# Graph attention scores: one exponential per tile from a bent logit row, and edge counts summed by TensorE straight from the nibble planes

A Trainium2 kernel in raw Bass, reviewed for correctness before it was run.

## The reference

~~~python
import numpy as np
import jax
import jax.numpy as jnp
def _softmax(x, axis=-1):
    return jax.nn.softmax(x, axis=axis)
def _gelu(x):
    return jax.nn.gelu(x, approximate=True)
def _silu(x):
    return jax.nn.silu(x)
def _sigmoid(x):
    return jax.nn.sigmoid(x)
def _layernorm(x, axis=-1, eps=1e-05):
    m = jnp.mean(x, axis=axis, keepdims=True)
    v = jnp.var(x, axis=axis, keepdims=True)
    return (x - m) / jnp.sqrt(v + eps)
def _scatter_add(tgt, idx, src, axis=0):
    return tgt.at[idx].add(src)
def _segment_sum(src, seg, n):
    return jax.ops.segment_sum(src, seg, n)
kernel_name = 'mk_gnn_preln_d2_gnn_r32_62fa8a'
def setup_inputs(seed: int=0):
    np.random.seed(seed)
    _w = jnp.asarray
    def _rec_inputs():
        import jax
        import jax.numpy as jnp
        _gk = jax.random.key(seed)
        x = -8.776e-05 + 1 * jax.random.normal(jax.random.fold_in(_gk, 1), (1250, 128), jnp.float32)
        src = jax.random.randint(jax.random.fold_in(_gk, 2), (20000,), 0, 1250, jnp.int32)
        dst = jnp.minimum((1250 * jax.random.uniform(jax.random.fold_in(_gk, 3), (20000,)) ** 2.0).astype(jnp.int32), 39999)
        _o = jnp.argsort(dst, stable=True)
        src = src[_o]
        dst = dst[_o]
        edge_attr_4 = jax.random.uniform(jax.random.fold_in(_gk, 12), (20000, 4), jnp.float32, 0.0, 1)
        return (x, src, dst, edge_attr_4)
    x, src, dst, edge_attr_4 = _rec_inputs()
    def _L0_gnn_setup():
        import jax, jax.numpy as jnp
        import numpy as np
        N = 1250
        E = 20000
        D = 128
        ALPHA = 0.2
        key = jax.random.key(seed)
        ks = jax.random.split(key, 12)
        s = 1.0 / np.sqrt(D)
        return {'h': jax.random.normal(ks[0], (N, D), jnp.float32), 'src': jax.random.randint(ks[1], (E,), 0, N, jnp.int32), 'dst': jax.random.randint(ks[2], (E,), 0, N, jnp.int32), 'W': jax.random.normal(ks[3], (D, D), jnp.float32) * s, 'b_W': jnp.zeros((D,), jnp.float32), 'a_src': jax.random.normal(ks[4], (D,), jnp.float32) * s, 'a_dst': jax.random.normal(ks[5], (D,), jnp.float32) * s, 'a_b': jnp.zeros((1,), jnp.float32), 'res_W': jax.random.normal(ks[6], (D, D), jnp.float32) * s, 'res_b': jnp.zeros((D,), jnp.float32), 'Wi': jax.random.normal(ks[7], (3 * D, D), jnp.float32) * s, 'Wh_g': jax.random.normal(ks[8], (3 * D, D), jnp.float32) * s, 'bi': jnp.zeros((3 * D,), jnp.float32), 'bh': jnp.zeros((3 * D,), jnp.float32)}
    _L0_gnn_all = _L0_gnn_setup()
    _L0_gnn_in = {k: v for k, v in _L0_gnn_all.items() if k in ('W', 'b_W', 'a_src', 'a_dst', 'a_b', 'res_W', 'res_b', 'Wi', 'Wh_g', 'bi', 'bh')}
    del _L0_gnn_all
    def _L1_gnn_setup():
        import jax, jax.numpy as jnp
        import numpy as np
        N_NODES = 3125
        N_EDGES = 50000
        HIDDEN = 128
        N_ETYPES = 4
        N_STEPS = 4
        def _gru_cell(x, h, W_ih, W_hh, b_ih, b_hh):
            gi = x @ W_ih.T + b_ih
            gh = h @ W_hh.T + b_hh
            ir, iz, inn = jnp.split(gi, 3, axis=1)
            hr, hz, hn = jnp.split(gh, 3, axis=1)
            r = jax.nn.sigmoid(ir + hr)
            z = jax.nn.sigmoid(iz + hz)
            n = jnp.tanh(inn + r * hn)
            return (1.0 - z) * n + z * h
        key = jax.random.key(seed)
        ks = jax.random.split(key, 10)
        s = 1.0 / np.sqrt(HIDDEN)
        node_feat = jax.random.normal(ks[0], (N_NODES, HIDDEN), dtype=jnp.float32)
        edge_index = jax.random.randint(ks[1], (2, N_EDGES), 0, N_NODES)
        edge_feat = jax.random.uniform(ks[2], (N_EDGES, N_ETYPES), dtype=jnp.float32)
        W_edge = jax.random.uniform(ks[3], (N_ETYPES, HIDDEN, HIDDEN), minval=-s, maxval=s, dtype=jnp.float32)
        b_edge = jax.random.uniform(ks[4], (N_ETYPES, HIDDEN), minval=-s, maxval=s, dtype=jnp.float32)
        W_ih = jax.random.uniform(ks[5], (3 * HIDDEN, HIDDEN), minval=-s, maxval=s, dtype=jnp.float32)
        W_hh = jax.random.uniform(ks[6], (3 * HIDDEN, HIDDEN), minval=-s, maxval=s, dtype=jnp.float32)
        b_ih = jax.random.uniform(ks[7], (3 * HIDDEN,), minval=-s, maxval=s, dtype=jnp.float32)
        b_hh = jax.random.uniform(ks[8], (3 * HIDDEN,), minval=-s, maxval=s, dtype=jnp.float32)
        return {'node_feat': node_feat, 'edge_index': edge_index, 'edge_feat': edge_feat, 'W_edge': W_edge, 'b_edge': b_edge, 'W_ih': W_ih, 'W_hh': W_hh, 'b_ih': b_ih, 'b_hh': b_hh}
    _L1_gnn_all = _L1_gnn_setup()
    _L1_gnn_in = {k: v for k, v in _L1_gnn_all.items() if k in ('W_edge', 'b_edge', 'W_ih', 'W_hh', 'b_ih', 'b_hh')}
    del _L1_gnn_all
    return {'x': x, 'src': src, 'dst': dst, 'edge_attr_4': edge_attr_4, 'L0_gnn_W': _L0_gnn_in['W'], 'L0_gnn_b_W': _L0_gnn_in['b_W'], 'L0_gnn_a_src': _L0_gnn_in['a_src'], 'L0_gnn_a_dst': _L0_gnn_in['a_dst'], 'L0_gnn_a_b': _L0_gnn_in['a_b'], 'L0_gnn_res_W': _L0_gnn_in['res_W'], 'L0_gnn_res_b': _L0_gnn_in['res_b'], 'L0_gnn_Wi': _L0_gnn_in['Wi'], 'L0_gnn_Wh_g': _L0_gnn_in['Wh_g'], 'L0_gnn_bi': _L0_gnn_in['bi'], 'L0_gnn_bh': _L0_gnn_in['bh'], 'L1_gnn_W_edge': _L1_gnn_in['W_edge'], 'L1_gnn_b_edge': _L1_gnn_in['b_edge'], 'L1_gnn_W_ih': _L1_gnn_in['W_ih'], 'L1_gnn_W_hh': _L1_gnn_in['W_hh'], 'L1_gnn_b_ih': _L1_gnn_in['b_ih'], 'L1_gnn_b_hh': _L1_gnn_in['b_hh']}
def reference(x, src, dst, edge_attr_4, L0_gnn_W, L0_gnn_b_W, L0_gnn_a_src, L0_gnn_a_dst, L0_gnn_a_b, L0_gnn_res_W, L0_gnn_res_b, L0_gnn_Wi, L0_gnn_Wh_g, L0_gnn_bi, L0_gnn_bh, L1_gnn_W_edge, L1_gnn_b_edge, L1_gnn_W_ih, L1_gnn_W_hh, L1_gnn_b_ih, L1_gnn_b_hh):
    import jax
    import jax.numpy as jnp
    def _L0_gnn_ref(h, src, dst, W, b_W, a_src, a_dst, a_b, res_W, res_b, Wi, Wh_g, bi, bh):
        import jax, jax.numpy as jnp
        import numpy as np
        N = 1250
        E = 20000
        D = 128
        ALPHA = 0.2
        Wh = h @ W.T + b_W
        s_s = Wh @ a_src
        s_d = Wh @ a_dst
        e = jax.nn.leaky_relu(s_s[src] + s_d[dst] + a_b[0], ALPHA)
        m = jax.ops.segment_max(e, dst, num_segments=N)
        m = jnp.where(jnp.isfinite(m), m, 0.0)
        ex = jnp.exp(e - m[dst])
        denom = jax.ops.segment_sum(ex, dst, num_segments=N)
        attn = ex / jnp.where(denom > 0, denom, 1.0)[dst]
        h_prime = jax.ops.segment_sum(attn[:, None] * Wh[src], dst, num_segments=N)
        h_prime = h_prime + h @ res_W.T + res_b
        gi = h_prime @ Wi.T + bi
        gh = h @ Wh_g.T + bh
        i_r, i_z, i_n = jnp.split(gi, 3, axis=-1)
        h_r, h_z, h_n = jnp.split(gh, 3, axis=-1)
        r = jax.nn.sigmoid(i_r + h_r)
        z = jax.nn.sigmoid(i_z + h_z)
        n = jnp.tanh(i_n + r * h_n)
        return (1.0 - z) * n + z * h
    def _L1_gnn_ref(node_feat, edge_index, edge_feat, W_edge, b_edge, W_ih, W_hh, b_ih, b_hh):
        import jax, jax.numpy as jnp
        import numpy as np
        N_NODES = 3125
        N_EDGES = 50000
        HIDDEN = 128
        N_ETYPES = 4
        N_STEPS = 4
        def _gru_cell(x, h, W_ih, W_hh, b_ih, b_hh):
            gi = x @ W_ih.T + b_ih
            gh = h @ W_hh.T + b_hh
            ir, iz, inn = jnp.split(gi, 3, axis=1)
            hr, hz, hn = jnp.split(gh, 3, axis=1)
            r = jax.nn.sigmoid(ir + hr)
            z = jax.nn.sigmoid(iz + hz)
            n = jnp.tanh(inn + r * hn)
            return (1.0 - z) * n + z * h
        etypes = jnp.argmax(edge_feat, axis=1)
        src, dst = (edge_index[0], edge_index[1])
        N = node_feat.shape[0]
        h = node_feat
        for _ in range(N_STEPS):
            trans = jnp.einsum('nd,tod->tno', h, W_edge) + b_edge[:, None, :]
            msg = trans[etypes, src]
            a = jax.ops.segment_sum(msg, dst, num_segments=N)
            h = _gru_cell(a, h, W_ih, W_hh, b_ih, b_hh)
        return h
    edge_index = jnp.stack([src, dst])
    h = jnp.maximum(_layernorm(x, axis=-1), 0.0)
    x = x + _L0_gnn_ref(h, src, dst, L0_gnn_W, L0_gnn_b_W, L0_gnn_a_src, L0_gnn_a_dst, L0_gnn_a_b, L0_gnn_res_W, L0_gnn_res_b, L0_gnn_Wi, L0_gnn_Wh_g, L0_gnn_bi, L0_gnn_bh)
    h = jnp.maximum(_layernorm(x, axis=-1), 0.0)
    x = x + _L1_gnn_ref(h, edge_index, edge_attr_4, L1_gnn_W_edge, L1_gnn_b_edge, L1_gnn_W_ih, L1_gnn_W_hh, L1_gnn_b_ih, L1_gnn_b_hh)
    return x
_drawn_inputs = setup_inputs
def setup_inputs(seed=0):
    import zlib
    import numpy as np
    out = dict(_drawn_inputs(seed))
    spreads = {'L0_gnn_b_W': (0.0, 0.1),
     'L0_gnn_res_b': (0.0, 0.1),
     'L0_gnn_bi': (0.0, 0.1),
     'L0_gnn_bh': (0.0, 0.376)}
    factors = {'L0_gnn_a_src': 2.837, 'L0_gnn_a_dst': 7.617}
    for name, (base, spread) in spreads.items():
        noise = np.random.default_rng([zlib.crc32(name.encode()), seed]).standard_normal(out[name].shape)
        drawn = base * np.exp(spread * noise) if base else spread * noise
        out[name] = jnp.asarray(drawn.astype(out[name].dtype))
    for name, factor in factors.items():
        out[name] = (out[name] * factor).astype(out[name].dtype)
    return out
~~~

## The kernel before

This version passed the check below.

Parts that the change does not touch are left out, as marked.

~~~python
from contextlib import ExitStack
from collections import namedtuple
import numpy as np
import concourse.bass as bass
from concourse import mybir
ALU = mybir.AluOpType
ACT = mybir.ActivationFunctionType
AX = mybir.AxisListType
F32 = mybir.dt.float32
F16 = mybir.dt.float16
BF16 = mybir.dt.bfloat16
F8 = mybir.dt.float8e4
I32 = mybir.dt.int32
U16 = mybir.dt.uint16
P = 128
N = 1250
E = 20000
TYPES = 4
STEPS = 4
NT = -(-N // P)
NP = NT * P
LAST = N - (NT - 1) * P
ET = -(-E // P)
EFULL = E // P
EREST = E - EFULL * P
GROUP = 6
LANE_PART = 18
SIXTH = 10923
WIN = 64
NW = NP // WIN
ETP = -(-ET // GROUP) * GROUP
assert all((n * SIXTH) >> 16 == n // GROUP for n in range(2 * P))
SLOTS = NW * ETP
CELLS = NT * WIN
HALF = CELLS // 2
CH = 256
NCH = NP // CH
BASE = 16
ROOM = 22627.0
UNIT = 512.0
LOW_NIBBLES = 0x0F0F
READY = 8
SLOPE = 0.2
EPS = 1e-5
FAR = 1e30
LOWEST = -1e20
PAD_DST = 1 << 13
W_GAT, W_RES, W_GI, W_GH, W_IH, W_HH, W_EDGE, NWT = 0, 1, 2, 5, 8, 11, 14, 18
B_W, A_SRC, A_DST, B_RES, B_GI, B_GH, B_IH, B_HH, B_EDGE, NB = 0, 1, 2, 3, 4, 7, 10, 13, 16, 20
def build(nc, x, src, dst, attr, W, b_W, a_src, a_dst, a_b, res_W, res_b, Wi, Wh_g, bi, bh,
          W_edge, b_edge, W_ih, W_hh, b_ih, b_hh, out):
    with ExitStack() as ctx:
        def sb(name, shape, dt):
            return ctx.enter_context(nc.sbuf_tensor(name, shape, dt))
        def ps(name, shape, dt=F32):
            return ctx.enter_context(nc.psum_tensor(name, shape, dt))
        def sem(name):
            return ctx.enter_context(nc.semaphore(name))
        def sems(tag, names):
            return namedtuple("Semaphores", names)(*(sem(tag + n) for n in names.split()))
        ident = sb("ident", [P, P], F32)
# ... lines 62 to 101 left out
        below = sb("below", [P, 2, NW], F32)
        above = sb("above", [P, 2, NW], F32)
        ranks = sb("ranks", [P, 2, 2, NW], F32)
        best40 = sb("best40", [2 * NW, 1], F32)
        rg_i = sb("rg_i", [1, 2, NW], I32)
        rg_f = sb("rg_f", [1, 2, NW], F32)
        table = sb("table", [1, NW], I32)
        fields = sb("fields", [P, 3, ETP], F32)
        cell_w = sb("cell_w", [P, 2, ETP], F32)
        cell_hot = sb("cell_hot", [P, GROUP, CELLS], BF16)
        digit_words = sb("digit_words", [P, 2, NT * P], U16)
        packed = digit_words[:, 0]
        pair_sum = digit_words[:, 1]
        full = digit_words[:].rearrange("p a n -> p (a n)")[:, 0:4 * TYPES * P].bitcast(F32).rearrange(
            "p (u n) -> p u n", u=2)
        count = sb("count", [P, NT * P], F32)
        count_sum = sb("count_sum", [P, NT], F32)
        excess = sb("excess", [P, NT * P], BF16)
        excess_sum = sb("excess_sum", [P, NT], F32)
        nibbles = sb("nibbles", [P, 2, NT, NP], U16)
        A8 = nibbles[:].rearrange("p a i n -> p (a i n)").bitcast(F8).rearrange(
            "p (a i n b) -> p a i n b", a=2, i=NT, b=2)
        cell_f = cell_hot[:].rearrange("p u c -> p (u c)").bitcast(F32)
        hnb, vv, nn = (cell_f[:, 2 * q * CH:2 * (q + 1) * CH].rearrange("p (q n) -> p q n", q=2) for q in range(3))
        uu = cell_f[:, 6 * CH:7 * CH]
        aS = sb("aS", [P, 2, CH], F32)
        rz = sb("rz", [P, 2, 2, CH], F32)
        dd = sb("dd", [P, CH], F32)
        ee = sb("ee", [P, CH], F32)
        absent = sb("absent", [P, NT * P], F32)
        masked = absent
        s_rows = sb("s_rows", [P, NT * P], F32)
        top_col = sb("top_col", [P, 1], F32)
        logit_col = sb("logit_col", [P, 1], F32)
        lmax_col = sb("lmax_col", [P, 1], F32)
        shift_col = sb("shift_col", [P, 2], F32)
        exp_a = sb("exp_a", [P, NT * P], F32)
        exp_b = sb("exp_b", [P, NT * P], F32)
        lane_no = exp_b[:, 0:P * LANE_PART // 2].bitcast(F16).rearrange("p (l k) -> p l k", l=P)
        denom = sb("denom", [P, 1], F32)
        denom_r = sb("denom_r", [P, 1], F32)
        s_dst = sb("s_dst", [P, NT], F32)
        ab_col = sb("ab_col", [P, 1], F32)
        xn = sb("xn", [P, NT, P], F32)
        hn = sb("hn", [P, NT, P], F32)
        hT = sb("hT", [P, NP], F32)
        probT = sb("probT", [P, NP], F32)
        w_gat = sb("w_gat", [P, P + 1], F32)
        b_cols = sb("b_cols", [P, P], F32)
        proj = sb("proj", [P, 4], F32)
        dst_bias = sb("dst_bias", [P, 1], F32)
        Wh = sb("Wh", [P, NT, P + 1], F32)
        attn = sb("attn", [P, NT, P], F32)
        biasT = probT
        h1 = sb("h1", [P, NP], F32)
        edge_rows = sb("edge_rows", [P, TYPES * P], F32)
        edge_sq = sb("edge_sq", [P, TYPES], F32)
        edge_b = sb("edge_b", [P, TYPES], F32)
        edge_q = sb("edge_q", [P, 4], F32)
        edge_up = sb("edge_up", [P, 1], F32)
        edge_down = sb("edge_down", [P, 2], F32)
        squares = attn[:, 0:TYPES]
        spread = attn[:, TYPES:2 * TYPES]
        stats = sb("stats", [P, NT, 6], F32)
        mv = sb("mv", [P, NT, 2], F32)
        var_e = sb("var_e", [P, NT], F32)
        rstd = sb("rstd", [P, NT], F32)
        nmr = sb("nmr", [P, NT], F32)
        pair_f8 = pair_sum.bitcast(F8).rearrange("p (i d b) -> p i d b", i=NT, b=2)
        spare = nibbles[:].rearrange("p a i n -> p (a i n)")
        sums = spare[:, 0:2 * TYPES * NP].bitcast(F32).rearrange("p (t n) -> p t n", t=TYPES)
        lane_slot = spare[:, 2 * TYPES * NP:2 * TYPES * NP + GROUP * P].bitcast(BF16).rearrange(
            "p (u l) -> p u l", u=GROUP)
        at = 2 * TYPES * NP + GROUP * P
        count32 = spare[:, at:at + 2 * NT * P].bitcast(F32)
        at += 2 * NT * P
        by_type = spare[:, at:at + 2 * (TYPES + 1) * ETP].bitcast(F32)
        total = sb("total", [P, 2], F32)
        verdict = sb("verdict", [1, 2], F32)
        general = sb("general", [1, 1], I32)
        wn = sb("wn", [P, NWT, P], F32)
        wT = sb("wT", [P, NWT, P], F32)
        brow = sb("brow", [NB, P], F32)
        bcol = sb("bcol", [P, NB], F32)
        gb = sb("gb", [P, 2, 4], F32)
        x1 = wn[:, 0:NT]
        big = ps("big", [P, 4, 512])
        small = ps("small", [P, 4, 512])
        psA, psB, psC, psD = (small[:, q] for q in range(4))
        smallf = small[:].rearrange("p b c -> p (b c)")
        bigf = big[:].rearrange("p b c -> p (b c)")
        L = sems("ld_", "attr src dst x w0 w1 w2 w3 w4 w5 w6 bias ab out")
        C = sems("c_", "iota pads const ident ident16 free")
        S0 = sems("s0_", "chain rows ranks ranks_T best best_T table fields_T fields "
                  "w_T w_sb bias_sb hn stats var rstd norm lanes "
                  "h_T h_sb b_cols proj_ps proj folded Wh_ps Wh s_ps s_rows s_dst")
        E1 = sems("e_", "sq link bound scale bias wide w_T w_sb spread rows_ps rows")
        K = sems("k_", "cellw taken pair slot window evac digits conv countT absent counted excess rowmax logit "
                 "lmax shift exps larger probs probT probsb agg denom recip attn")
        G = sems("g_", "a_ps aS gates rz z uu vv n dd ee h turn")
        T = sems("t_", "ps full hi lo")
        X = sems("x_", "ps sum stats mv var rstd norm hn hT_ps hT")
        F = sems("f_", "ps out")
        V = sems("v_", "total total_ps verdict general")
        Z = sems("z_", "start weights cells slot pair window counts sums kept biased zero nodes nodes_sb taken")
        block = ctx.enter_context(nc.Block())
        def fwin(f):
            return f.rearrange("p (i d) -> p i d", i=NT)
        def there(n):
            return not isinstance(n, int) or 0 <= n < NT
        def later(n, k=1):
            return not isinstance(n, int) or n >= k
        def edge_tiles(eng, j, ahead):
# ... lines 215 to 254 left out
        def _(pool):
# ... lines 256 to 271 left out
            g.memset(ones[:], 1.0).then_inc(C.const, 1)
            g.memset(Wh[:, :, P:P + 1], 1.0).then_inc(C.const, 1)
            def norm_scale():
                pool.wait_ge(S0.var, 1)
# ... lines 276 to 281 left out
            g.tensor_tensor(edge_b[:], be, be, ALU.mult)
            g.tensor_scalar(edge_sq[:], edge_sq[:], 256.0, None, ALU.mult).then_inc(E1.link, 1)
            pool.wait_ge(E1.link, 1)
            g.tensor_tensor(edge_sq[:], edge_sq[:], edge_b[:], ALU.add).then_inc(E1.link, 1)
            pool.wait_ge(E1.link, 2)
            g.tensor_tensor(edge_q[:, 0:2], edge_sq[:, 0:2], edge_sq[:, 2:4], ALU.add).then_inc(E1.link, 1)
            pool.wait_ge(E1.link, 3)
            g.tensor_tensor(edge_q[:, 2:3], edge_q[:, 0:1], edge_q[:, 1:2], ALU.add).then_inc(E1.link, 1)
            pool.wait_ge(E1.link, 4)
            g.tensor_scalar(edge_q[:, 2:3], edge_q[:, 2:3], 1e-30, None, ALU.add).then_inc(E1.link, 1)
            pool.wait_ge(E1.link, 5)
            g.tensor_tensor(edge_q[:, 3:4], edge_q[:, 2:3], power[:, 0:1], ALU.pow).then_inc(E1.bound, 1)
            pool.wait_ge(E1.scale, 1)
            g.tensor_tensor(edge_b[:], be, edge_up[:, 0:1].to_broadcast([P, TYPES]), ALU.mult).then_inc(E1.bias, 1)
            def chunk_scale(y, c):
                i = slice(2 * c, 2 * c + 2)
                pool.wait_ge(X.var, y + 1)
                g.tensor_tensor(rstd[:, i], var_e[:, i], power[:, i], ALU.pow).then_inc(X.rstd, 1)
            def slow_cells(n, J):
                pool.wait_ge(Z.window, 2 * n + 1)
                for half in range(2):
                    last = g.tensor_tensor(cell_w[:, half], fields[:, 2],
# ... lines 304 to 319 left out
        def _(act):
            a = nc.scalar
            a.dma_start(wn[:, W_GAT], W).then_inc(L.w0, 16)
            a.dma_start(brow[B_W:B_W + 1], b_W.rearrange("(a d) -> a d", a=1)).then_inc(L.bias, 16)
            a.dma_start(brow[A_SRC:A_SRC + 1], a_src.rearrange("(a d) -> a d", a=1)).then_inc(L.bias, 16)
            a.dma_start(brow[A_DST:A_DST + 1], a_dst.rearrange("(a d) -> a d", a=1)).then_inc(L.bias, 16)
            a.dma_start(brow[B_RES:B_RES + 1], res_b.rearrange("(a d) -> a d", a=1)).then_inc(L.bias, 16)
            for v, at in ((bi, B_GI), (bh, B_GH), (b_ih, B_IH), (b_hh, B_HH)):
                a.dma_start(brow[at:at + 3], v.rearrange("(a d) -> a d", d=P)).then_inc(L.bias, 16)
            a.dma_start(ab_col[:], a_b.rearrange("(a b) -> a b", a=1).to_broadcast([P, 1])).then_inc(L.ab, 16)
            a.dma_start(wn[:, W_RES], res_W).then_inc(L.w1, 16)
            for v, at, s in ((Wi, W_GI, L.w2), (Wh_g, W_GH, L.w3), (W_ih, W_IH, L.w4), (W_hh, W_HH, L.w5)):
                a.dma_start(wn[:, at:at + 3], v.rearrange("(g o) d -> o g d", o=P)).then_inc(s, 16)
            a.dma_start(wn[:, W_EDGE:W_EDGE + TYPES], W_edge.rearrange("t o d -> o t d")).then_inc(L.w6, 16)
            a.dma_start(brow[B_EDGE:B_EDGE + TYPES], b_edge).then_inc(L.bias, 16)
            act.wait_ge(S0.fields_T, 1)
            a.copy(fields[:, 0:2], psC.rearrange("p (f k) -> p f k", f=2)[:, :, 0:ETP]).then_inc(S0.fields, 1)
            a.copy(lanes16[:], psC[:, 0:ETP])
            a.copy(fields[:, 2], psD[:, 0:ETP]).then_inc(S0.fields, 1)
            def layernorm_relu(tiles):
# ... lines 340 to 342 left out
                return last
            def evac(J, half):
                act.wait_ge(K.window, 2 * J + half + 1)
                if J > 0:
                    act.wait_ge(K.digits, J)
                o = packed.rearrange("p (i d) -> p i d", i=NT)[:, :, half * WIN:(half + 1) * WIN]
                a.copy(o.rearrange("p (b i) d -> p b i d", b=2),
                       big[:, 2 * half:2 * half + 2, 0:HALF].rearrange("p b (i d) -> p b i d", d=WIN)
                       ).then_inc(K.evac, 1)
            def absences(n):
                act.wait_ge(K.countT, n + 1)
                if later(n):
                    act.wait_ge(K.exps, n)
                a.activation(absent[:], smallf[:, 0:NP], ACT.Relu, bias=far[:, 0:1], scale=-FAR).then_inc(K.absent, 1)
            def counts_out(n, total=None):
                if later(n):
                    act.wait_ge(K.probs, n)
                a.activation(count[:], smallf[:, 0:NP], ACT.Copy, accum_out=total).then_inc(K.counted, 1)
            def excesses(n):
                act.wait_ge(K.counted, n + 1)
                if n > 0:
                    act.wait_ge(K.excess, n)
                a.activation(excess[:], count[:], ACT.Relu, bias=few[:, 0:1],
                             accum_out=excess_sum[:, n:n + 1]).then_inc(K.excess, 1)
            def exponentials(n):
                act.wait_ge(K.shift, n + 1)
                if later(n):
                    act.wait_ge(K.probT, n)
                a.activation(exp_a[:], masked[:], ACT.Exp, bias=shift_col[:, 0:1])
                a.activation(exp_b[:], masked[:], ACT.Exp, bias=shift_col[:, 1:2], scale=SLOPE).then_inc(K.exps, 1)
            def probs_out(n):
                act.wait_ge(K.probT, n + 1)
                if later(n):
                    act.wait_ge(K.agg, n)
                a.copy(probT[:], smallf[:, 0:NP]).then_inc(K.probsb, 1)
            def attn_out(n, J):
                act.wait_ge(K.recip, n + 1)
                a.activation(attn[:, bass.ds(J, 1)].rearrange("p a d -> p (a d)"), psD[:, 0:P], ACT.Copy,
                             scale=denom_r[:, 0:1]).then_inc(K.attn, 1)
            def turn(J):
                if there(J - 1):
                    evac(J - 1, 1)
# ... lines 385 to 401 left out
            act.wait_ge(S0.bias_sb, 1)
            a.activation(b_cols[:], ones[:], ACT.Copy, scale=bcol[:, B_W:B_W + 1]).then_inc(S0.b_cols, 1)
            act.wait_ge(S0.proj_ps, 1)
            a.copy(proj[:], psA[:, 0:4]).then_inc(S0.proj, 1)
            act.wait_ge(S0.proj, 1)
            act.wait_ge(L.ab, 16)
            a.copy(w_gat[:, P:P + 1], proj[:, 1:2])
            a.activation(dst_bias[:], proj[:, 3:4], ACT.Identity, bias=ab_col[:, 0:1])
            a.activation(a_rows[:], ones[:], ACT.Copy, scale=proj[:, 0:1]).then_inc(S0.folded, 1)
            for k in range(3):
                act.wait_ge(S0.w_T, 2 + k)
                a.copy(wT[:, 2 + 4 * k:6 + 4 * k], big[:, k].rearrange("p (m o) -> p m o", o=P)).then_inc(S0.w_sb, 1)
            act.wait_ge(S0.norm, 1)
            layernorm_relu(range(NT)).then_inc(S0.hn, 1)
            act.wait_ge(S0.h_T, 1)
            a.copy(hT[:], smallf[:, 0:NP]).then_inc(S0.h_sb, 1)
            act.wait_ge(S0.Wh_ps, 1)
            act.wait_ge(S0.folded, 1)
            tiles3 = small[:, 0:3, 0:3 * (P + 1)].rearrange("p b (i o) -> p b i o", o=P + 1)
            a.copy(Wh[:, 0:9, 0:P].rearrange("p (b i) o -> p b i o", b=3), tiles3[:, :, :, 0:P])
            a.copy(Wh[:, 9, 0:P], psD[:, 0:P]).then_inc(S0.Wh, 1)
            a.activation(s_dst[:, 0:9].rearrange("p (b i) -> p b i", b=3), tiles3[:, :, :, P], ACT.Identity,
                         bias=dst_bias[:, 0:1])
            a.activation(s_dst[:, 9:10], psD[:, P:P + 1], ACT.Identity, bias=dst_bias[:, 0:1]).then_inc(S0.s_dst, 1)
            act.wait_ge(L.w6, 16)
            for t in range(TYPES):
                last = a.activation(squares[:, t], wn[:, W_EDGE + t], ACT.Square, accum_out=edge_sq[:, t:t + 1])
            last.then_inc(E1.sq, 1)
            turn(0)
            act.wait_ge(S0.s_ps, 1)
            a.activation(s_rows[:], smallf[:, 0:NP], ACT.Identity, bias=proj[:, 2:3]).then_inc(S0.s_rows, 1)
            turn(1)
            act.wait_ge(E1.scale, 1)
            a.activation(wn[:, W_EDGE:NWT], wn[:, W_EDGE:NWT], ACT.Copy, scale=edge_up[:, 0:1]).then_inc(E1.wide, 1)
            act.wait_ge(E1.bias, 1)
            for t in range(TYPES):
                last = a.activation(spread[:, t], ident[:], ACT.Copy, scale=edge_b[:, t:t + 1])
            last.then_inc(E1.spread, 1)
            act.wait_ge(E1.w_T, 1)
            a.copy(wT[:, W_EDGE:NWT], psD.rearrange("p (t o) -> p t o", o=P)).then_inc(E1.w_sb, 1)
            turn(2)
            act.wait_ge(E1.rows_ps, 1)
            a.copy(edge_rows[:], psD).then_inc(E1.rows, 1)
            for J in range(3, NT):
                turn(J)
            def attention_in(g, c):
# ... lines 448 to 450 left out
                a.activation(aS[:, g % 2], big[:, c % 2, 0:CH], ACT.Identity,
                             bias=bcol[:, B_RES:B_RES + 1]).then_inc(G.aS, 1)
            def cell_gates(layer, g, q, k, w, first=False):
                bank_rz, bank_n = cell_banks(layer, k)
# ... lines 455 to 458 left out
                a.activation(hnb[:, q, 0:w], bank_n[:, CH:CH + w], ACT.Identity, bias=gb[:, layer, 3:4],
                             scale=0.5).then_inc(G.rz, 1)
                a.activation(rz[:, q, 1, 0:w], bank_rz[:, CH:CH + w], ACT.Tanh, bias=gb[:, layer, 1:2],
                             scale=0.5).then_inc(G.z, 1)
            def cell_new(g, q, w, first=False):
                act.wait_ge(G.vv, g + 1)
# ... lines 465 to 530 left out
            def slow_counts(n):
                act.wait_ge(Z.window, 2 * n + 3)
                o = count32.rearrange("p (i d) -> p i d", i=NT)
                for half in range(2):
# ... lines 535 to 583 left out
        def _(dve):
# ... lines 585 to 613 left out
            dve.wait_ge(S0.ranks_T, 1)
            v.tensor_reduce(best40[:], psA[0:2 * NW, 0:2 * P], AX.X, ALU.max).then_inc(S0.best, 1)
            dve.wait_ge(L.attr, 48)
            link(v.tensor_reduce(best, attr_r, AX.X, ALU.max))
# ... lines 618 to 625 left out
            v.scalar_tensor_tensor(fields_r[:, 1], notb[:, 2], float(BASE ** 3 - BASE ** 2), fields_r[:, 1],
                                   ALU.mult, ALU.add).then_inc(S0.rows, 1)
            dve.wait_ge(L.x, 32)
            for i in range(NT):
# ... lines 630 to 634 left out
            def edge_scales():
# ... lines 636 to 638 left out
                link(v.tensor_scalar(up, up, 23, 23, ALU.logical_shift_right, ALU.logical_shift_left))
                v.tensor_scalar(down, up, -1.0, float(263 << 23), ALU.mult, ALU.add).then_inc(E1.scale, 1)
            def window_cells(j, half):
                if j >= 2:
                    dve.wait_ge(K.pair, ends[j - 2])
                v.tensor_scalar(cell_w[:, half], fields[:, 2], -float(CELLS * j), None, ALU.add).then_inc(K.cellw, 1)
            dve.wait_ge(S0.stats, 1)
            v.tensor_scalar(var_e[:], mv[:, :, 1], EPS, None, ALU.add).then_inc(S0.var, 1)
            dve.wait_ge(S0.best_T, 1)
            dve.wait_ge(C.const, 6)
# ... lines 649 to 654 left out
            link(v.tensor_scalar(rg_f[:, 1], rg_i[:, 1], 1.0, 256.0 * GROUP, ALU.max, ALU.mult))
            v.tensor_tensor(table[:], rg_f[:, 1], rg_f[:, 0], ALU.add).then_inc(S0.table, 1)
            dve.wait_ge(S0.fields, 2)
            window_cells(0, 0)
# ... lines 659 to 661 left out
            for k in range(0, ETP, LANE_PART):
                last = v.tensor_tensor(lane_hot[:, :, k:k + LANE_PART],
                                       lanes16[:, k:k + LANE_PART].unsqueeze(1).to_broadcast([P, P, LANE_PART]),
                                       lane_no[:], ALU.is_equal)
            last.then_inc(S0.lanes, 1)
            def gate_biases():
                dve.wait_ge(S0.bias_sb, 1)
# ... lines 669 to 673 left out
            def one_hots(j, half, tiles_of):
                first, tiles, ahead = tiles_of
                dve.wait_ge(K.cellw, j + 1)
                dve.sem_inc(K.taken, 1)
                with dve.Fori(0, tiles, GROUP) as k:
# ... lines 679 to 681 left out
                    for u in range(0, GROUP, 2):
                        dve.wait_ge(K.slot, before + u + 2)
                        for slot in (u, u + 1):
                            last = v.tensor_scalar(cell_hot[:, slot], iota[:],
                                                   cell_w[:, half, bass.ds(tile + slot, 1)],
                                                   fields[:, 1, bass.ds(tile + slot, 1)],
                                                   ALU.is_equal, ALU.mult)
                        last.then_inc(K.pair, 2)
            def read_digits(n):
                dve.wait_ge(K.evac, 2 * n + 2)
                pk = packed.rearrange("p (i d) -> p i d", i=NT)
                v.tensor_scalar(nibbles[:, 0, :, n * P:(n + 1) * P], pk, LOW_NIBBLES, None, ALU.bitwise_and)
                v.tensor_scalar(nibbles[:, 1, :, n * P:(n + 1) * P], pk, 4, LOW_NIBBLES,
                                ALU.logical_shift_right, ALU.bitwise_and).then_inc(K.digits, 1)
                dve.wait_ge(K.digits, n + 1)
                if later(n):
                    dve.wait_ge(K.countT, n)
                v.tensor_tensor(pair_sum.rearrange("p (i d) -> p i d", i=NT), nibbles[:, 0, :, n * P:(n + 1) * P],
                                nibbles[:, 1, :, n * P:(n + 1) * P], ALU.add).then_inc(K.conv, 1)
            def row_max(n, J):
                dve.wait_ge(K.absent, n + 1)
                if not isinstance(n, int):
                    dve.sem_inc(Z.taken, 1)
                v.tensor_tensor_reduce(masked[:], s_rows[:], absent[:], 1.0, LOWEST, ALU.subtract, ALU.max,
                                       top_col[:, 0:1]).then_inc(K.rowmax, 1)
                dve.wait_ge(K.rowmax, n + 1)
                sd = s_dst[:, bass.ds(J, 1)]
                v.tensor_tensor(logit_col[:], top_col[:], sd, ALU.add).then_inc(K.logit, 1)
                dve.wait_ge(K.logit, n + 1)
                v.scalar_tensor_tensor(lmax_col[:], logit_col[:], SLOPE, logit_col[:], ALU.mult,
                                       ALU.max).then_inc(K.lmax, 1)
                dve.wait_ge(K.lmax, n + 1)
                if later(n):
                    dve.wait_ge(K.exps, n)
                v.tensor_tensor(shift_col[:, 0:1], sd, lmax_col[:], ALU.subtract)
                v.scalar_tensor_tensor(shift_col[:, 1:2], sd, SLOPE, lmax_col[:], ALU.mult,
                                       ALU.subtract).then_inc(K.shift, 1)
            def weigh(n):
                dve.wait_ge(K.exps, n + 1)
                v.tensor_tensor(exp_a[:], exp_a[:], exp_b[:], ALU.max).then_inc(K.larger, 1)
                dve.wait_ge(K.larger, n + 1)
                dve.wait_ge(K.counted, n + 1)
                v.tensor_tensor(exp_a[:], exp_a[:], count[:], ALU.mult).then_inc(K.probs, 1)
            def reciprocals(n):
                dve.wait_ge(K.agg, n + 1)
                v.tensor_scalar(denom[:], psD[:, P:P + 1], 1e-30, None, ALU.max).then_inc(K.denom, 1)
                dve.wait_ge(K.denom, n + 1)
                if later(n):
                    dve.wait_ge(K.attn, n)
                v.reciprocal(denom_r[:], denom[:]).then_inc(K.recip, 1)
            def next_range(j):
                if j < NW:
                    ranges[j], ends[j] = edge_tiles(dve, j, ends[j - 1])
            def turn(J):
                if there(J):
# ... lines 737 to 748 left out
                    row_max(J - 1, J - 1)
                if there(J + 1):
                    window_cells(2 * J + 3, 1)
                if there(J - 3):
                    reciprocals(J - 3)
            dve.wait_ge(S0.table, 1)
            ranges, ends = {}, {-1: 0}
            next_range(0)
            for J in range(NT):
                turn(J)
                if J == 0:
                    gate_biases()
                if J == 1:
                    edge_scales()
            def totals():
                dve.wait_ge(K.counted, NT)
                dve.wait_ge(K.excess, NT)
                v.tensor_reduce(total[:, 0:1], count_sum[:], AX.X, ALU.add)
                v.tensor_reduce(total[:, 1:2], excess_sum[:], AX.X, ALU.add).then_inc(V.total, 1)
            def verdicts():
                dve.wait_ge(V.total_ps, 1)
                v.tensor_scalar(verdict[:, 0:1], psA[0:1, 0:1], float(E), None, ALU.not_equal)
                v.tensor_scalar(verdict[:, 1:2], psA[0:1, 1:2], 0.0, None, ALU.is_gt).then_inc(V.verdict, 1)
                dve.wait_ge(V.verdict, 1)
                v.tensor_tensor(general[:], verdict[:, 0:1], verdict[:, 1:2], ALU.max).then_inc(V.general, 1)
            def cell_front(layer, g, q, k, w, first=False):
                dve.wait_ge(G.rz, g + 1)
# ... lines 776 to 782 left out
                v.scalar_tensor_tensor(vv[:, q, 0:w], cell_banks(layer, k)[1][:, 0:w], gb[:, layer, 2:3], uu[:, 0:w],
                                       ALU.add, ALU.add).then_inc(G.vv, 1)
            def cell_back(layer, c, g, q, w):
                h = (hT, h1)[layer]
                cs = slice(c * CH, c * CH + w)
                dve.wait_ge(G.n, g + 1)
                v.tensor_tensor(dd[:, 0:w], h[:, cs], nn[:, q, 0:w], ALU.subtract).then_inc(G.dd, 1)
                dve.wait_ge(G.dd, g + 1)
                dve.wait_ge(G.z, g + 1)
# ... lines 792 to 794 left out
                v.scalar_tensor_tensor(h1[:, cs], ee[:, 0:w], 0.5, nn[:, q, 0:w], ALU.mult,
                                       ALU.add).then_inc(G.h, 1)
            def first_front(c):
                cell_front(0, c, c % 2, c, CH, c < 2)
            def first_back(c):
                cell_back(0, c, c, c % 2, CH)
            def layer_sum(y, c):
                i = slice(2 * c, 2 * c + 2)
                dve.wait_ge(X.ps, y + 1)
                v.tensor_tensor(x1[:, i], xn[:, i], nodes_bank(c).rearrange("p (i d) -> p i d", d=P),
                                ALU.add).then_inc(X.sum, 1)
                dve.wait_ge(X.sum, y + 1)
                for i in (2 * c, 2 * c + 1):
                    last = v.bn_stats(stats[:, i], x1[:, i])
                last.then_inc(X.stats, 1)
            def variances(y, c):
# ... lines 811 to 815 left out
                i = slice(2 * c, 2 * c + 2)
                v.tensor_scalar(var_e[:, i], mv[:, i, 1], EPS, None, ALU.add).then_inc(X.var, 1)
            def second_norm(y, c):
                i = slice(2 * c, 2 * c + 2)
                dve.wait_ge(X.rstd, y + 1)
                v.scalar_tensor_tensor(nmr[:, i], mv[:, i, 0], -1.0, rstd[:, i], ALU.mult, ALU.mult).then_inc(X.norm, 1)
            def features_in(s, i):
                n = NT * s + i
                dve.wait_ge(T.ps, n + 1)
                if n >= 2:
                    dve.wait_ge(T.lo, n - 1)
                v.tensor_tensor(full[:, i % 2], big[:, i % 2], edge_rows[:], ALU.add).then_inc(T.full, 1)
            def split_lo(s, i):
                dve.wait_ge(T.hi, NT * s + i + 1)
                v.tensor_tensor(m16[s % 2][:, i, 1], full[:, i % 2], m16[s % 2][:, i, 0],
                                ALU.subtract).then_inc(T.lo, 1)
            read_digits(NT - 1)
            weigh(NT - 2)
# ... lines 834 to 1010 left out
        def _(pe):
# ... lines 1012 to 1027 left out
            def spans():
                for lo in range(0, NP, 512):
                    yield lo, min(NP, lo + 512)
            pe.wait_ge(L.bias, 16 * 9)
            pe.wait_ge(L.w0, 16)
            pe.wait_ge(L.w1, 16)
# ... lines 1034 to 1042 left out
            pe.wait_ge(S0.bias_sb, 1)
            pe.wait_ge(S0.b_cols, 1)
            mm(psA[:, 0:2], wn[:, W_GAT], bcol[:, A_SRC:A_DST + 1], start=True, stop=True, skip_group_check=True)
            mm(psA[:, 2:4], b_cols[:], bcol[:, A_SRC:A_DST + 1], start=True, stop=True,
               skip_group_check=True).then_inc(S0.proj_ps, 1)
            pe.wait_ge(S0.table, 1)
            pe.wait_ge(S0.fields, 2)
            pe.wait_ge(S0.proj, 1)
            pe.wait_ge(S0.hn, 1)
            for i in range(NT):
                last = t_.transpose(smallf[:, i * P:(i + 1) * P], hn[:, i], ident[:])
            last.then_inc(S0.h_T, 1)
            pe.wait_ge(S0.h_sb, 1)
            pe.wait_ge(S0.folded, 1)
            for i in range(NT):
                o = small[:, i // 3, i % 3 * (P + 1):(i % 3 + 1) * (P + 1)]
                mm(o, hT[:, i * P:(i + 1) * P], w_gat[:], start=True, stop=False, skip_group_check=True)
                last = mm(o[:, 0:P], ones[0:1, :], brow[B_W:B_W + 1], start=False, stop=True, skip_group_check=True)
            last.then_inc(S0.Wh_ps, 1)
            def score_rows():
                pe.wait_ge(S0.Wh, 1)
                pe.wait_ge(S0.s_dst, 1)
                for lo, hi in spans():
                    last = mm(smallf[:, lo:hi], a_rows[:], hT[:, lo:hi], start=True, stop=True)
                last.then_inc(S0.s_ps, 1)
            def window(j, half, tiles_of):
                if later(j, 2):
                    pe.wait_ge(K.evac, j - 1)
                for b in range(2):
                    mm(big[:, 2 * half + b, 0:HALF], zero16[:, 0:P], zero16[:], start=True, stop=False,
                       skip_group_check=True)
                first, tiles, ahead = tiles_of
                with pe.Fori(0, tiles, GROUP) as k:
# ... lines 1076 to 1078 left out
                    for u in range(0, GROUP, 2):
                        pe.wait_ge(K.pair, before + u + 2)
                        for slot in (u, u + 1):
                            for b in range(2):
                                last = mm(big[:, 2 * half + b, 0:HALF],
                                          lane_hot[:, :, bass.ds(tile + slot, 1)].rearrange("p l a -> p (l a)"),
                                          cell_hot[:, slot, b * HALF:(b + 1) * HALF],
                                          start=False, stop=False, skip_group_check=True)
                        last.then_inc(K.slot, 2)
                for b in range(2):
                    last = mm(big[:, 2 * half + b, 0:2], zero16[:, 0:P], zero16[:, 0:2], start=False, stop=True,
                              skip_group_check=True)
                last.then_inc(K.window, 1)
            def count_turn(n):
                pe.wait_ge(K.conv, n + 1)
                if n >= 2:
                    pe.wait_ge(K.probsb, n - 1)
                else:
                    pe.wait_ge(S0.s_rows, 1)
                for i in range(NT):
                    for b in range(2):
                        last = mm(smallf[:, i * P:(i + 1) * P], pair_f8[:, i, :, b], ident16[:], start=(b == 0),
                                  stop=(b == 1), skip_group_check=True)
                last.then_inc(K.countT, 1)
            def prob_turn(n, counted):
                pe.wait_ge(K.probs, n + 1)
                pe.wait_ge(K.absent, counted)
                pe.wait_ge(K.counted, counted)
                for i in range(NT):
                    last = t_.transpose(smallf[:, i * P:(i + 1) * P], exp_a[:, i * P:(i + 1) * P], ident[:])
                last.then_inc(K.probT, 1)
            def aggregate(n):
                pe.wait_ge(K.probsb, n + 1)
                if later(n):
                    pe.wait_ge(K.attn, n)
                for i in range(NT):
                    last = mm(psD[:, 0:P + 1], probT[:, i * P:(i + 1) * P], Wh[:, i], start=(i == 0),
                              stop=(i == NT - 1), skip_group_check=True)
                last.then_inc(K.agg, 1)
            def edge_weights():
                pe.wait_ge(E1.wide, 1)
# ... lines 1120 to 1130 left out
            def turn(J):
# ... lines 1132 to 1141 left out
                if there(J - 2):
                    prob_turn(J - 2, min(J, NT))
            pe.wait_ge(S0.lanes, 1)
            pe.wait_ge(C.ident16, 1)
            pe.wait_ge(S0.w_sb, 4)
            pe.sem_inc(K.slot, GROUP)
# ... lines 1148 to 1161 left out
            def gates_x(layer, g, c, k, q):
# ... lines 1163 to 1168 left out
                mm(bank_rz[:, CH:CH + w], wT[:, wx + 1], a, start=False, stop=True,
                   skip_group_check=True).then_inc(G.gates, 1)
            def cell_free(g):
                pe.wait_ge(G.vv, g + 1)
                pe.wait_ge(G.z, g + 1)
            def residual(c, attended):
                pe.wait_ge(K.attn, attended)
                mm(big[:, c % 2, 0:CH], wT[:, W_RES], hT[:, c * CH:(c + 1) * CH], start=True, stop=False,
                   skip_group_check=True)
# ... lines 1178 to 1436 left out
INPUTS = ["x", "src", "dst", "edge_attr_4", "L0_gnn_W", "L0_gnn_b_W", "L0_gnn_a_src", "L0_gnn_a_dst",
# ... lines 1438 to 1440 left out
def kernel(**inputs):
# ... lines 1442 to 1446 left out
    for name in INPUTS:
        a = np.ascontiguousarray(inputs[name])
        arrays["in_" + name] = a
        args.append(nc.dram_tensor("in_" + name, a.shape, mybir.dt.from_np(a.dtype), kind="ExternalInput").ap())
    o = nc.dram_tensor("out_0", (N, P), F32, kind="ExternalOutput").ap()
# ... lines 1452 to 1454 left out
~~~

## The change

The leaky-ReLU logit is rewritten as `0.2*sd + max(s + 0.8*sd, 0.2*s)`. One `scalar_tensor_tensor` then builds `bent` and a single `Exp` replaces two exponentials and a maximum. Absent edges are no longer masked before the exponential; `weigh` caps the result at `CEIL` and multiplies by the edge count, which is zero for them. The byte-wise `pair_sum` step is dropped, and `count_turn` accumulates the four nibble planes of `A8` in PSUM instead.

~~~diff
--- before.py
+++ after.py
@@ -40,8 +40,9 @@
 UNIT = 512.0
 LOW_NIBBLES = 0x0F0F
 READY = 8
 SLOPE = 0.2
+CEIL = 1e30
 EPS = 1e-5
 FAR = 1e30
 LOWEST = -1e20
 PAD_DST = 1 << 13
@@ -110,9 +111,8 @@
         cell_w = sb("cell_w", [P, 2, ETP], F32)
         cell_hot = sb("cell_hot", [P, GROUP, CELLS], BF16)
         digit_words = sb("digit_words", [P, 2, NT * P], U16)
         packed = digit_words[:, 0]
-        pair_sum = digit_words[:, 1]
         full = digit_words[:].rearrange("p a n -> p (a n)")[:, 0:4 * TYPES * P].bitcast(F32).rearrange(
             "p (u n) -> p u n", u=2)
         count = sb("count", [P, NT * P], F32)
         count_sum = sb("count_sum", [P, NT], F32)
@@ -129,19 +129,22 @@
         dd = sb("dd", [P, CH], F32)
         ee = sb("ee", [P, CH], F32)
         absent = sb("absent", [P, NT * P], F32)
         masked = absent
+        bent = absent
         s_rows = sb("s_rows", [P, NT * P], F32)
         top_col = sb("top_col", [P, 1], F32)
         logit_col = sb("logit_col", [P, 1], F32)
         lmax_col = sb("lmax_col", [P, 1], F32)
-        shift_col = sb("shift_col", [P, 2], F32)
+        shift_col = sb("shift_col", [P, 1], F32)
         exp_a = sb("exp_a", [P, NT * P], F32)
         exp_b = sb("exp_b", [P, NT * P], F32)
         lane_no = exp_b[:, 0:P * LANE_PART // 2].bitcast(F16).rearrange("p (l k) -> p l k", l=P)
         denom = sb("denom", [P, 1], F32)
         denom_r = sb("denom_r", [P, 1], F32)
         s_dst = sb("s_dst", [P, NT], F32)
+        s_lift = sb("s_lift", [P, NT], F32)
+        s_flat = exp_b
         ab_col = sb("ab_col", [P, 1], F32)
         xn = sb("xn", [P, NT, P], F32)
         hn = sb("hn", [P, NT, P], F32)
         hT = sb("hT", [P, NP], F32)
@@ -166,9 +169,8 @@
         mv = sb("mv", [P, NT, 2], F32)
         var_e = sb("var_e", [P, NT], F32)
         rstd = sb("rstd", [P, NT], F32)
         nmr = sb("nmr", [P, NT], F32)
-        pair_f8 = pair_sum.bitcast(F8).rearrange("p (i d b) -> p i d b", i=NT, b=2)
         spare = nibbles[:].rearrange("p a i n -> p (a i n)")
         sums = spare[:, 0:2 * TYPES * NP].bitcast(F32).rearrange("p (t n) -> p t n", t=TYPES)
         lane_slot = spare[:, 2 * TYPES * NP:2 * TYPES * NP + GROUP * P].bitcast(BF16).rearrange(
             "p (u l) -> p u l", u=GROUP)
@@ -193,12 +195,12 @@
         L = sems("ld_", "attr src dst x w0 w1 w2 w3 w4 w5 w6 bias ab out")
         C = sems("c_", "iota pads const ident ident16 free")
         S0 = sems("s0_", "chain rows ranks ranks_T best best_T table fields_T fields "
                   "w_T w_sb bias_sb hn stats var rstd norm lanes "
-                  "h_T h_sb b_cols proj_ps proj folded Wh_ps Wh s_ps s_rows s_dst")
+                  "h_T h_sb b_cols proj_ps proj folded Wh_ps Wh s_ps s_rows s_flat s_dst s_lift")
         E1 = sems("e_", "sq link bound scale bias wide w_T w_sb spread rows_ps rows")
-        K = sems("k_", "cellw taken pair slot window evac digits conv countT absent counted excess rowmax logit "
-                 "lmax shift exps larger probs probT probsb agg denom recip attn")
+        K = sems("k_", "cellw taken pair slot window evac digits countT absent counted excess rowmax logit "
+                 "lmax shift bent exps probs probT probsb agg denom recip attn")
         G = sems("g_", "a_ps aS gates rz z uu vv n dd ee h turn")
         T = sems("t_", "ps full hi lo")
         X = sems("x_", "ps sum stats mv var rstd norm hn hT_ps hT")
         F = sems("f_", "ps out")
@@ -364,13 +366,13 @@
                     act.wait_ge(K.excess, n)
                 a.activation(excess[:], count[:], ACT.Relu, bias=few[:, 0:1],
                              accum_out=excess_sum[:, n:n + 1]).then_inc(K.excess, 1)
             def exponentials(n):
+                act.wait_ge(K.bent, n + 1)
                 act.wait_ge(K.shift, n + 1)
                 if later(n):
                     act.wait_ge(K.probT, n)
-                a.activation(exp_a[:], masked[:], ACT.Exp, bias=shift_col[:, 0:1])
-                a.activation(exp_b[:], masked[:], ACT.Exp, bias=shift_col[:, 1:2], scale=SLOPE).then_inc(K.exps, 1)
+                a.activation(exp_a[:], bent[:], ACT.Exp, bias=shift_col[:, 0:1]).then_inc(K.exps, 1)
             def probs_out(n):
                 act.wait_ge(K.probT, n + 1)
                 if later(n):
                     act.wait_ge(K.agg, n)
@@ -429,8 +431,11 @@
             last.then_inc(E1.sq, 1)
             turn(0)
             act.wait_ge(S0.s_ps, 1)
             a.activation(s_rows[:], smallf[:, 0:NP], ACT.Identity, bias=proj[:, 2:3]).then_inc(S0.s_rows, 1)
+            act.wait_ge(S0.s_rows, 1)
+            act.wait_ge(S0.lanes, 1)
+            a.activation(s_flat[:], s_rows[:], ACT.Copy, scale=SLOPE).then_inc(S0.s_flat, 1)
             turn(1)
             act.wait_ge(E1.scale, 1)
             a.activation(wn[:, W_EDGE:NWT], wn[:, W_EDGE:NWT], ACT.Copy, scale=edge_up[:, 0:1]).then_inc(E1.wide, 1)
             act.wait_ge(E1.bias, 1)
@@ -692,37 +697,31 @@
                 pk = packed.rearrange("p (i d) -> p i d", i=NT)
                 v.tensor_scalar(nibbles[:, 0, :, n * P:(n + 1) * P], pk, LOW_NIBBLES, None, ALU.bitwise_and)
                 v.tensor_scalar(nibbles[:, 1, :, n * P:(n + 1) * P], pk, 4, LOW_NIBBLES,
                                 ALU.logical_shift_right, ALU.bitwise_and).then_inc(K.digits, 1)
-                dve.wait_ge(K.digits, n + 1)
-                if later(n):
-                    dve.wait_ge(K.countT, n)
-                v.tensor_tensor(pair_sum.rearrange("p (i d) -> p i d", i=NT), nibbles[:, 0, :, n * P:(n + 1) * P],
-                                nibbles[:, 1, :, n * P:(n + 1) * P], ALU.add).then_inc(K.conv, 1)
             def row_max(n, J):
                 dve.wait_ge(K.absent, n + 1)
                 if not isinstance(n, int):
                     dve.sem_inc(Z.taken, 1)
                 v.tensor_tensor_reduce(masked[:], s_rows[:], absent[:], 1.0, LOWEST, ALU.subtract, ALU.max,
                                        top_col[:, 0:1]).then_inc(K.rowmax, 1)
                 dve.wait_ge(K.rowmax, n + 1)
                 sd = s_dst[:, bass.ds(J, 1)]
+                v.scalar_tensor_tensor(bent[:], s_rows[:], s_lift[:, bass.ds(J, 1)], s_flat[:], ALU.add,
+                                       ALU.max).then_inc(K.bent, 1)
                 v.tensor_tensor(logit_col[:], top_col[:], sd, ALU.add).then_inc(K.logit, 1)
                 dve.wait_ge(K.logit, n + 1)
                 v.scalar_tensor_tensor(lmax_col[:], logit_col[:], SLOPE, logit_col[:], ALU.mult,
                                        ALU.max).then_inc(K.lmax, 1)
                 dve.wait_ge(K.lmax, n + 1)
                 if later(n):
                     dve.wait_ge(K.exps, n)
-                v.tensor_tensor(shift_col[:, 0:1], sd, lmax_col[:], ALU.subtract)
-                v.scalar_tensor_tensor(shift_col[:, 1:2], sd, SLOPE, lmax_col[:], ALU.mult,
+                v.scalar_tensor_tensor(shift_col[:], sd, SLOPE, lmax_col[:], ALU.mult,
                                        ALU.subtract).then_inc(K.shift, 1)
             def weigh(n):
                 dve.wait_ge(K.exps, n + 1)
-                v.tensor_tensor(exp_a[:], exp_a[:], exp_b[:], ALU.max).then_inc(K.larger, 1)
-                dve.wait_ge(K.larger, n + 1)
                 dve.wait_ge(K.counted, n + 1)
-                v.tensor_tensor(exp_a[:], exp_a[:], count[:], ALU.mult).then_inc(K.probs, 1)
+                v.scalar_tensor_tensor(exp_a[:], exp_a[:], CEIL, count[:], ALU.min, ALU.mult).then_inc(K.probs, 1)
             def reciprocals(n):
                 dve.wait_ge(K.agg, n + 1)
                 v.tensor_scalar(denom[:], psD[:, P:P + 1], 1e-30, None, ALU.max).then_inc(K.denom, 1)
                 dve.wait_ge(K.denom, n + 1)
@@ -757,8 +756,12 @@
             for J in range(NT):
                 turn(J)
                 if J == 0:
                     gate_biases()
+                    dve.wait_ge(S0.s_dst, 1)
+                    v.tensor_scalar(s_lift[:], s_dst[:], 1.0 - SLOPE, None, ALU.mult).then_inc(S0.s_lift, 1)
+                    dve.wait_ge(S0.s_lift, 1)
+                    dve.wait_ge(S0.s_flat, 1)
                 if J == 1:
                     edge_scales()
             def totals():
                 dve.wait_ge(K.counted, NT)
@@ -1089,17 +1092,17 @@
                     last = mm(big[:, 2 * half + b, 0:2], zero16[:, 0:P], zero16[:, 0:2], start=False, stop=True,
                               skip_group_check=True)
                 last.then_inc(K.window, 1)
             def count_turn(n):
-                pe.wait_ge(K.conv, n + 1)
+                pe.wait_ge(K.digits, n + 1)
                 if n >= 2:
                     pe.wait_ge(K.probsb, n - 1)
                 else:
                     pe.wait_ge(S0.s_rows, 1)
                 for i in range(NT):
-                    for b in range(2):
-                        last = mm(smallf[:, i * P:(i + 1) * P], pair_f8[:, i, :, b], ident16[:], start=(b == 0),
-                                  stop=(b == 1), skip_group_check=True)
+                    for q in range(TYPES):
+                        last = mm(smallf[:, i * P:(i + 1) * P], A8[:, q // 2, i, n * P:(n + 1) * P, q % 2], ident16[:],
+                                  start=(q == 0), stop=(q == TYPES - 1), skip_group_check=True)
                 last.then_inc(K.countT, 1)
             def prob_turn(n, counted):
                 pe.wait_ge(K.probs, n + 1)
                 pe.wait_ge(K.absent, counted)
~~~

## The check

The check is the build for the chip, then a run in the instruction-level simulator with its race detector on. The run must end, and the outputs must be finite and agree with the reference within bounds. The ways it can end:

A. it passes
B. a data race: two accesses to the same memory (SBUF, PSUM or DRAM) that nothing orders, a PSUM bank conflict among them
C. a semaphore race: a wait that different increments can meet, or an increment or clear that is not ordered with a wait and can change what the wait sees
D. deadlock or hang: instructions wait on each other for ever, whether the build finds the cycle, the simulator stops, or the run times out
E. NaN or inf turns up in an output or on the way
F. wrong values: finite, but they differ from the reference by more than the check allows
G. a read of memory that was never written or still holds another tile's data, or an access out of bounds
H. the build refuses the kernel: no space, an operand or instruction that the hardware rules do not allow, or a check of the builder such as low-precision accumulation
I. the chip stops the program with an error

## The review, before the run

**Algebra.** `max(s+sd, 0.2(s+sd)) = 0.2*sd + max(s + 0.8*sd, 0.2*s)`. `s_lift` is `0.8*sd`, `s_flat` is `0.2*s`, and `shift_col` is `0.2*sd - lmax`. This matches the reference for every present edge, where the exponent is at most 0.

**`absent`/`masked`/`bent`, one buffer.**
- ACT writes it in `absences`, behind `K.exps >= n`.
- DVE rewrites it as `masked`, waits `K.rowmax`, then writes `bent`.
- ACT reads it behind `act.wait_ge(K.bent, n + 1)`.
- Each producer increments once per `n`, so the chain closes.

**`s_flat = exp_b`.** The old tenant `lane_no` is read by DVE before `S0.lanes`, and ACT waits for `S0.lanes` and `S0.s_rows` before writing. The visible code no longer writes `exp_b` afterwards. DVE waits `S0.s_flat` and `S0.s_lift` before the first `row_max`.

**Deadlock.** DVE now stops after `turn(0)` until ACT has written `s_flat`. That needs ACT `turn(0)` and `S0.s_ps`.
- `evac(0, 0)` needs only window 0, whose one-hots DVE issues before the stop.
- `score_rows` waits on `S0.Wh` and `S0.s_dst`, both earlier in ACT.
- Its call site is not shown. It must precede `count_turn(0)`, which already waits `S0.s_rows`. The stop would hang only if that call followed window 2.

**Counts.**
- `A8[:, q // 2, i, n*P:(n+1)*P, q % 2]` runs over both planes and both bytes, the same four digits as before.
- Bytes 0 to 15 are linear as fp8e4, so this sum is at least as exact as the byte sum.
- Each column block finishes its four matmuls before the next block's `start`. Clearing the bank's written-bits therefore hurts no open group (the Trainium skill, PSUM page).
- `K.digits` is incremented by the later of the two nibble writes. Each `n` owns its own slice, so dropping the `K.countT` wait is safe.
- `count_turn(1)` still follows `evac(1, 1)` through `K.digits`, and therefore follows ACT's reads of `smallf` for tile 0.

**`exp_a`, `count`, `shift_col`.** The rewrites are guarded by `K.probT`, `K.probs` and `K.exps`, as before. `K.larger` and `K.conv` have no visible user left.

**Space and rules.** `s_lift` adds 40 bytes per partition and the net gain is one semaphore. All new Vector operands start at partition 0.

**Least trusted: the unmasked exponential on rows without edges.** `NP` is 1280 and `N` is 1250, so the last tile has 30 padding destinations with no edge on any input.
- `absent` is 1e30 across such a row, so `top_col` stays at `LOWEST = -1e20`.
- `lmax = max(0.2 * -1e20, -1e20) = -2e19`, and `shift_col` is about +2e19.
- The old code added this to -1e30 or -2e29 and got 0.
- The new code adds it to `bent`, a number of ordinary size, so `a.activation(exp_a[:], bent[:], ACT.Exp, ...)` evaluates exp(2e19), which is +inf in fp32. This fills 30 partitions of `exp_a` in tile 9 on every run.

On ordinary rows, absent logits exceed the maximum by some tens at most, so no overflow is expected there.

`min(inf, 1e30) * 0` is 0, so the final values should be right: `denom` is clamped to 1e-30 and the padding is harmless. The cap comes one instruction too late to keep infinity out of SBUF, because `exp_a` holds it between `K.exps` and `K.probs`. If the simulator tests instruction results or operands for finiteness, this stops the run; if only outputs are tested, the version passes. Flooring `lmax_col` at a modest negative value would remove the infinity for empty rows.

Chances: A 0.42, B 0.03, C 0.01, D 0.03, E 0.46, F 0.02, G 0.01, H 0.02, I 0.00.

Forecast: E

## The result

The version produced NaN or inf.

~~~text
NonfiniteError: dt.float32@absent_set:[[1280, 128], [1, 1280]]_acted has 38400 nonfinite elements, 23.4375%
~~~

## The repair

A later version passed the same check. Against the failing version:

~~~diff
--- before.py
+++ after.py
@@ -137,18 +137,19 @@
         lmax_col = sb("lmax_col", [P, 1], F32)
         shift_col = sb("shift_col", [P, 1], F32)
         exp_a = sb("exp_a", [P, NT * P], F32)
         exp_b = sb("exp_b", [P, NT * P], F32)
         lane_no = exp_b[:, 0:P * LANE_PART // 2].bitcast(F16).rearrange("p (l k) -> p l k", l=P)
         denom = sb("denom", [P, 1], F32)
         denom_r = sb("denom_r", [P, 1], F32)
         s_dst = sb("s_dst", [P, NT], F32)
         s_lift = sb("s_lift", [P, NT], F32)
+        s_low = sb("s_low", [P, 1], F32)
         s_flat = exp_b
         ab_col = sb("ab_col", [P, 1], F32)
         xn = sb("xn", [P, NT, P], F32)
         hn = sb("hn", [P, NT, P], F32)
         hT = sb("hT", [P, NP], F32)
         probT = sb("probT", [P, NP], F32)
         w_gat = sb("w_gat", [P, P + 1], F32)
         b_cols = sb("b_cols", [P, P], F32)
         proj = sb("proj", [P, 4], F32)
@@ -700,21 +701,21 @@
                                 ALU.logical_shift_right, ALU.bitwise_and).then_inc(K.digits, 1)
             def row_max(n, J):
                 dve.wait_ge(K.absent, n + 1)
                 if not isinstance(n, int):
                     dve.sem_inc(Z.taken, 1)
                 v.tensor_tensor_reduce(masked[:], s_rows[:], absent[:], 1.0, LOWEST, ALU.subtract, ALU.max,
                                        top_col[:, 0:1]).then_inc(K.rowmax, 1)
                 dve.wait_ge(K.rowmax, n + 1)
                 sd = s_dst[:, bass.ds(J, 1)]
-                v.scalar_tensor_tensor(bent[:], s_rows[:], s_lift[:, bass.ds(J, 1)], s_flat[:], ALU.add,
+                v.scalar_tensor_tensor(bent[:], masked[:], s_lift[:, bass.ds(J, 1)], s_flat[:], ALU.add,
                                        ALU.max).then_inc(K.bent, 1)
-                v.tensor_tensor(logit_col[:], top_col[:], sd, ALU.add).then_inc(K.logit, 1)
+                v.scalar_tensor_tensor(logit_col[:], top_col[:], s_low[:, 0:1], sd, ALU.max, ALU.add).then_inc(K.logit, 1)
                 dve.wait_ge(K.logit, n + 1)
                 v.scalar_tensor_tensor(lmax_col[:], logit_col[:], SLOPE, logit_col[:], ALU.mult,
                                        ALU.max).then_inc(K.lmax, 1)
                 dve.wait_ge(K.lmax, n + 1)
                 if later(n):
                     dve.wait_ge(K.exps, n)
                 v.scalar_tensor_tensor(shift_col[:], sd, SLOPE, lmax_col[:], ALU.mult,
                                        ALU.subtract).then_inc(K.shift, 1)
             def weigh(n):
@@ -753,20 +754,21 @@
             dve.wait_ge(S0.table, 1)
             ranges, ends = {}, {-1: 0}
             next_range(0)
             for J in range(NT):
                 turn(J)
                 if J == 0:
                     gate_biases()
                     dve.wait_ge(S0.s_dst, 1)
                     v.tensor_scalar(s_lift[:], s_dst[:], 1.0 - SLOPE, None, ALU.mult).then_inc(S0.s_lift, 1)
-                    dve.wait_ge(S0.s_lift, 1)
                     dve.wait_ge(S0.s_flat, 1)
+                    v.tensor_reduce(s_low[:], s_rows[:], AX.X, ALU.min).then_inc(S0.s_lift, 1)
+                    dve.wait_ge(S0.s_lift, 2)
                 if J == 1:
                     edge_scales()
             def totals():
                 dve.wait_ge(K.counted, NT)
                 dve.wait_ge(K.excess, NT)
                 v.tensor_reduce(total[:, 0:1], count_sum[:], AX.X, ALU.add)
                 v.tensor_reduce(total[:, 1:2], excess_sum[:], AX.X, ALU.add).then_inc(V.total, 1)
             def verdicts():
                 dve.wait_ge(V.total_ps, 1)
~~~

## Which parts matter

Each of these was run through the same check:

- only the part of the repair at lines 146 to 146 (from `s_flat = exp_b`) of the failing version: produced NaN or inf, as before
- the repair without its part at lines 709 to 711 (from `v.scalar_tensor_tensor(bent[:], s_rows[:], s_lift[:, bass.ds(J, 1)], s`) of the failing version: produced NaN or inf, as before
- the repair without its part at lines 762 to 764 (from `dve.wait_ge(S0.s_lift, 1)`) of the failing version: read memory that it had not written, or went out of bounds ("RuntimeError: Attempt to read data for sbuf tensor s_low (id: 56) accessed memory that's uninitialized")

## Why

**The fault.** The change stopped masking absent edges before the exponential but kept a row maximum taken from masked scores. The two halves of the exponent then disagree on a row with no edge at all.

Such rows always exist. `NP` is 1280 and `N` is 1250, so the last of the ten tiles holds 30 padding destinations. For one of them:

- `absences` gives 1e30 in every column, so `masked` is about -1e30 throughout.
- `v.tensor_tensor_reduce(masked[:], s_rows[:], absent[:], 1.0, LOWEST, ...)` starts its maximum at -1e20, so `top_col` is -1e20.
- `logit_col` is -1e20. `lmax_col` is `max(0.2 * -1e20, -1e20)`, which is -2e19.
- `shift_col`, which is `0.2*sd - lmax`, is about +2e19.
- `bent` is now built from the unmasked `s_rows`, so it has ordinary size.
- `a.activation(exp_a[:], bent[:], ACT.Exp, bias=shift_col[:, 0:1])` computes exp of about 2e19. In fp32 this is inf in all 1280 columns.

30 rows times 1280 columns is 38400, the count in the message, and 38400 of 128 × 1280 is 23.4375%. The name in the message carries `absent`, the buffer that `bent` aliases and that this `Exp` reads. That the suffix `_acted` means the result of the activation is inferred.

The version before had the same +2e19. It added it to -1e30 in one exponential and to -2e29 in the other, and both gave 0.

The new cap, `v.scalar_tensor_tensor(exp_a[:], exp_a[:], CEIL, count[:], ALU.min, ALU.mult)`, runs on DVE after the activation has produced the infinity. It cannot prevent it.

**The repair.** `s_low` is the smallest score in `s_rows`. The new `logit_col` line takes `max(top_col, s_low)` before adding `sd`. On a row with an edge this changes nothing, because `top_col` is already one of the scores. On an empty row, -1e20 becomes a real score and the shift has ordinary size.

The other changed line builds `bent` from `masked`. An absent edge then falls to the flat branch, `0.2*s`. Its exponent is at most `0.2*(s - top)`, with `s_low` in place of `top` on an empty row. Together the two lines bound the exponent, so they remove the overflow rather than hide it.

**What the part runs decide.**

- The declaration of `s_low` alone leaves the inf.
- The repair without the `bent` and `logit_col` lines leaves the inf, so at least one of that pair is needed.
- The repair without the reduction reads `s_low` unwritten. The reduction feeds the floor and must go with it.

The pair was never split. By arithmetic, masked `bent` without the floor still gives exp(2e19), so the floor cannot be left out (not run). The floor with unmasked `bent` leaves an empty row's exponent at no more than the spread of the scores, which gives a finite exp if that spread is below fp32's limit of about 88 (not run).

**Not involved.** The nibble planes in `count_turn`, the reuse of `exp_b` as `s_flat`, `s_lift` and the `CEIL` cap all remain in the version that passed.

**Not settled.** Whether the failing version's final outputs would have been right. By the code, `min(inf, 1e30) * 0` is 0 on those rows, but no run carried on past the error. The message also does not name a tile; the last tile is inferred from the count of 30.

## On a chip

Probably only the checker objects: by the code, the cap followed by a zero count turns an infinity on these rows into 0, and they are padding rows. The page of the Trainium skill on ScalarE activation tables sends inputs at or above a threshold to a saturation cubic, but nothing shown gives its value for exp at 2e19 or runs this on a chip.

## The review in hindsight

The review named the fault and the letter. The deciding step was to follow an empty row through the new code instead of only rows with edges: "so `top_col` stays at `LOWEST = -1e20`", then "`shift_col` is about +2e19", then the observation that `bent` is "a number of ordinary size". Its prediction, "This fills 30 partitions of `exp_a`", is the 30 × 1280 = 38400 of the message.

It also saw why the cap does not help: "The cap comes one instruction too late to keep infinity out of SBUF". That separated a correct final value from a clean intermediate. What it left open was whether the simulator tests intermediate values. Ending E in the list, "in an output or on the way", already named them, and the message confirms it.

Its suggested cure, a floor on `lmax_col`, acts on the same shift as the repair's floor on `top_col`, one instruction later; that variant was not run. The places it closed, such as the wait on `S0.s_flat`, the reuse of `exp_b` and the four-plane count, all stand in the version that passed.

## What to carry to other kernels

When a softmax stops masking its scores, check that the shift subtracted before the exponential is still a real score on rows with no valid entry, padding rows included. A sentinel such as -1e20 in the maximum did no harm here while the scores carried a larger one; once they do not, it reaches the exponent unless something floors it. A clamp after the exponential comes too late to keep the infinity from being produced, a zero multiply without the clamp would turn it into NaN, and this check stopped on that intermediate; bound the exponent instead.
